# Shortened first sweep of the chunked recurrence, with step-to-bank layout and semaphore offsets adjusted

A Trainium2 kernel in raw Bass, reviewed for correctness before it was run.

## The reference

~~~python
import numpy as np
import jax
import jax.numpy as jnp
def _softmax(x, axis=-1):
    return jax.nn.softmax(x, axis=axis)
def _gelu(x):
    return jax.nn.gelu(x, approximate=True)
def _silu(x):
    return jax.nn.silu(x)
def _sigmoid(x):
    return jax.nn.sigmoid(x)
def _layernorm(x, axis=-1, eps=1e-05):
    m = jnp.mean(x, axis=axis, keepdims=True)
    v = jnp.var(x, axis=axis, keepdims=True)
    return (x - m) / jnp.sqrt(v + eps)
def _scatter_add(tgt, idx, src, axis=0):
    return tgt.at[idx].add(src)
def _segment_sum(src, seg, n):
    return jax.ops.segment_sum(src, seg, n)
kernel_name = 'mk_conv_attn_hybrid_d2_conv_nchw128_r4_a0959e'
def setup_inputs(seed: int=0):
    np.random.seed(seed)
    _w = jnp.asarray
    def _rec_inputs():
        import jax
        import jax.numpy as jnp
        _gk = jax.random.key(seed)
        x = -0.0002422 + 1 * jax.random.normal(jax.random.fold_in(_gk, 1), (32, 32, 16, 25), jnp.float32)
        return x
    x = _rec_inputs()
    def _L0_conv_setup():
        import jax, jax.numpy as jnp
        import numpy as np
        B, CIN, COUT, T, V = (32, 32, 32, 16, 25)
        CB = COUT // 4
        K = 5
        EPS = 1e-05
        def _bn(x, p):
            g, b, m, v = (p[0], p[1], p[2], p[3])
            s = g / jnp.sqrt(v + EPS)
            return x * s[None, :, None, None] + (b - m * s)[None, :, None, None]
        def _c1x1(x, W):
            return jnp.einsum('oc,bctv->botv', W, x)
        def _tconv(x, W, d):
            return jax.lax.conv_general_dilated(x, W[:, :, :, None], window_strides=(1, 1), padding=((2 * d, 2 * d), (0, 0)), rhs_dilation=(d, 1), dimension_numbers=('NCHW', 'OIHW', 'NCHW'))
        key = jax.random.key(seed)
        ks = iter(jax.random.split(key, 40))
        def adj(k):
            r = jax.random.uniform(k, (V, V))
            a = jnp.minimum(((r < 0.12) | (r.T < 0.12)).astype(jnp.float32) + jnp.eye(V, dtype=jnp.float32), 1.0)
            return a / jnp.maximum(a.sum(axis=1, keepdims=True), 1e-06)
        def bnp(k, c):
            k1, k2, k3, k4 = jax.random.split(k, 4)
            return jnp.stack([1.0 + 0.1 * jax.random.normal(k1, (c,)), 0.1 * jax.random.normal(k2, (c,)), 0.1 * jax.random.normal(k3, (c,)), jax.random.uniform(k4, (c,), minval=0.5, maxval=1.5)])
        def w(k, shape, fan_in):
            return jax.random.normal(k, shape) * (1.0 / np.sqrt(fan_in))
        inp = {'x': jax.random.normal(next(ks), (B, CIN, T, V), dtype=jnp.float32), 'A_learned': jax.random.normal(next(ks), (V, V), dtype=jnp.float32), 'A_flat': adj(next(ks)), 'A_intra': adj(next(ks)), 'A_inter': adj(next(ks)), 'Wgc': w(next(ks), (COUT, CIN), CIN), 'bn_gc': bnp(next(ks), COUT), 'Wb1': w(next(ks), (CB, COUT), COUT), 'bn_b1': bnp(next(ks), CB), 'Wt1': w(next(ks), (CB, CB, K), CB * K), 'bn_t1': bnp(next(ks), CB), 'Wb2': w(next(ks), (CB, COUT), COUT), 'bn_b2': bnp(next(ks), CB), 'Wt2': w(next(ks), (CB, CB, K), CB * K), 'bn_t2': bnp(next(ks), CB), 'Wb3': w(next(ks), (CB, COUT), COUT), 'bn_b3': bnp(next(ks), CB), 'bn_p3': bnp(next(ks), CB), 'Wb4': w(next(ks), (CB, COUT), COUT), 'bn_b4': bnp(next(ks), CB)}
        return inp
    _L0_conv_all = _L0_conv_setup()
    _L0_conv_in = {k: v for k, v in _L0_conv_all.items() if k in ('A_learned', 'A_flat', 'A_intra', 'A_inter', 'Wgc', 'bn_gc', 'Wb1', 'bn_b1', 'Wt1', 'bn_t1', 'Wb2', 'bn_b2', 'Wt2', 'bn_t2', 'Wb3', 'bn_b3', 'bn_p3', 'Wb4', 'bn_b4')}
    del _L0_conv_all
    def _L1_attn_setup():
        import jax, jax.numpy as jnp
        import numpy as np
        EMBED_DIM = 32
        GAMMA = 1.0
        B, S = (4, 1024)
        key = jax.random.key(seed)
        ks = jax.random.split(key, 6)
        return {'inputs': jax.random.normal(ks[0], (B, S, EMBED_DIM), dtype=jnp.float32), 'rotation_params': jax.random.normal(ks[1], (EMBED_DIM * EMBED_DIM,), dtype=jnp.float32), 'entangle_params': jax.random.normal(ks[2], (EMBED_DIM * EMBED_DIM,), dtype=jnp.float32), 'Wq': jax.random.normal(ks[3], (EMBED_DIM, EMBED_DIM), dtype=jnp.float32) / np.sqrt(EMBED_DIM), 'Wk': jax.random.normal(ks[4], (EMBED_DIM, EMBED_DIM), dtype=jnp.float32) / np.sqrt(EMBED_DIM), 'Wv': jax.random.normal(ks[5], (EMBED_DIM, EMBED_DIM), dtype=jnp.float32) / np.sqrt(EMBED_DIM)}
    _L1_attn_all = _L1_attn_setup()
    _L1_attn_in = {k: v for k, v in _L1_attn_all.items() if k in ('rotation_params', 'entangle_params', 'Wq', 'Wk', 'Wv')}
    del _L1_attn_all
    def _L1_ffn_setup():
        import jax, jax.numpy as jnp
        import numpy as np
        BN_EPS = 1e-05
        key = jax.random.key(seed)
        k1, k2, k3 = jax.random.split(key, 3)
        B, T, I, H = (16, 512, 32, 32)
        x = jax.random.normal(k1, (B, T, I), dtype=jnp.float32)
        W = jax.random.normal(k2, (H, I), dtype=jnp.float32) * (1.0 / np.sqrt(I))
        V = jnp.linalg.qr(jax.random.normal(k3, (H, H), dtype=jnp.float32))[0]
        gamma = jnp.ones((H,), dtype=jnp.float32)
        beta = jnp.zeros((H,), dtype=jnp.float32)
        return {'x': x, 'W': W, 'V': V, 'gamma': gamma, 'beta': beta}
    _L1_ffn_all = _L1_ffn_setup()
    _L1_ffn_in = {k: v for k, v in _L1_ffn_all.items() if k in ('W', 'V', 'gamma', 'beta')}
    del _L1_ffn_all
    return {'x': x, 'L0_conv_A_learned': _L0_conv_in['A_learned'], 'L0_conv_A_flat': _L0_conv_in['A_flat'], 'L0_conv_A_intra': _L0_conv_in['A_intra'], 'L0_conv_A_inter': _L0_conv_in['A_inter'], 'L0_conv_Wgc': _L0_conv_in['Wgc'], 'L0_conv_bn_gc': _L0_conv_in['bn_gc'], 'L0_conv_Wb1': _L0_conv_in['Wb1'], 'L0_conv_bn_b1': _L0_conv_in['bn_b1'], 'L0_conv_Wt1': _L0_conv_in['Wt1'], 'L0_conv_bn_t1': _L0_conv_in['bn_t1'], 'L0_conv_Wb2': _L0_conv_in['Wb2'], 'L0_conv_bn_b2': _L0_conv_in['bn_b2'], 'L0_conv_Wt2': _L0_conv_in['Wt2'], 'L0_conv_bn_t2': _L0_conv_in['bn_t2'], 'L0_conv_Wb3': _L0_conv_in['Wb3'], 'L0_conv_bn_b3': _L0_conv_in['bn_b3'], 'L0_conv_bn_p3': _L0_conv_in['bn_p3'], 'L0_conv_Wb4': _L0_conv_in['Wb4'], 'L0_conv_bn_b4': _L0_conv_in['bn_b4'], 'L1_attn_rotation_params': _L1_attn_in['rotation_params'], 'L1_attn_entangle_params': _L1_attn_in['entangle_params'], 'L1_attn_Wq': _L1_attn_in['Wq'], 'L1_attn_Wk': _L1_attn_in['Wk'], 'L1_attn_Wv': _L1_attn_in['Wv'], 'L1_ffn_W': _L1_ffn_in['W'], 'L1_ffn_V': _L1_ffn_in['V'], 'L1_ffn_gamma': _L1_ffn_in['gamma'], 'L1_ffn_beta': _L1_ffn_in['beta']}
def reference(x, L0_conv_A_learned, L0_conv_A_flat, L0_conv_A_intra, L0_conv_A_inter, L0_conv_Wgc, L0_conv_bn_gc, L0_conv_Wb1, L0_conv_bn_b1, L0_conv_Wt1, L0_conv_bn_t1, L0_conv_Wb2, L0_conv_bn_b2, L0_conv_Wt2, L0_conv_bn_t2, L0_conv_Wb3, L0_conv_bn_b3, L0_conv_bn_p3, L0_conv_Wb4, L0_conv_bn_b4, L1_attn_rotation_params, L1_attn_entangle_params, L1_attn_Wq, L1_attn_Wk, L1_attn_Wv, L1_ffn_W, L1_ffn_V, L1_ffn_gamma, L1_ffn_beta):
    import jax
    import jax.numpy as jnp
    def _L0_conv_ref(x, A_learned, A_flat, A_intra, A_inter, Wgc, bn_gc, Wb1, bn_b1, Wt1, bn_t1, Wb2, bn_b2, Wt2, bn_t2, Wb3, bn_b3, bn_p3, Wb4, bn_b4):
        import jax, jax.numpy as jnp
        import numpy as np
        B, CIN, COUT, T, V = (32, 32, 32, 16, 25)
        CB = COUT // 4
        K = 5
        EPS = 1e-05
        def _bn(x, p):
            g, b, m, v = (p[0], p[1], p[2], p[3])
            s = g / jnp.sqrt(v + EPS)
            return x * s[None, :, None, None] + (b - m * s)[None, :, None, None]
        def _c1x1(x, W):
            return jnp.einsum('oc,bctv->botv', W, x)
        def _tconv(x, W, d):
            return jax.lax.conv_general_dilated(x, W[:, :, :, None], window_strides=(1, 1), padding=((2 * d, 2 * d), (0, 0)), rhs_dilation=(d, 1), dimension_numbers=('NCHW', 'OIHW', 'NCHW'))
        res = x
        h = CIN // 2
        x = jnp.concatenate([x[:, :h], jnp.einsum('bctv,vw->bctw', x[:, h:], A_flat)], axis=1)
        x = jnp.concatenate([jnp.einsum('bctv,vw->bctw', x[:, :h], A_intra), jnp.einsum('bctv,vw->bctw', x[:, h:], A_inter)], axis=1)
        Al = jnp.abs(A_learned)
        d = jnp.maximum(Al.sum(axis=1), 1e-06) ** (-0.5)
        An = d[:, None] * Al * d[None, :]
        x_agg = jnp.einsum('bctv,vw->bctw', x, An)
        y = jax.nn.relu(_bn(_c1x1(x + x_agg, Wgc), bn_gc))
        b1 = _bn(_tconv(jax.nn.relu(_bn(_c1x1(y, Wb1), bn_b1)), Wt1, 1), bn_t1)
        b2 = _bn(_tconv(jax.nn.relu(_bn(_c1x1(y, Wb2), bn_b2)), Wt2, 2), bn_t2)
        p = jax.nn.relu(_bn(_c1x1(y, Wb3), bn_b3))
        p = jax.lax.reduce_window(p, -jnp.inf, jax.lax.max, (1, 1, 3, 1), (1, 1, 1, 1), ((0, 0), (0, 0), (1, 1), (0, 0)))
        b3 = _bn(p, bn_p3)
        b4 = _bn(_c1x1(y, Wb4), bn_b4)
        out = jnp.concatenate([b1, b2, b3, b4], axis=1)
        return jax.nn.relu(out + res)
    def _L1_attn_ref(inputs, rotation_params, entangle_params, Wq, Wk, Wv):
        import jax, jax.numpy as jnp
        import numpy as np
        EMBED_DIM = 32
        GAMMA = 1.0
        B, S = (4, 1024)
        D = EMBED_DIM
        rot = rotation_params.reshape(D, -1)
        ent = entangle_params.reshape(D, -1)
        rotated = jnp.einsum('bsd,de->bse', inputs, rot)
        entangled = jnp.einsum('bsd,de->bse', inputs, ent)
        Q = jnp.einsum('bsd,ed->bse', rotated, Wq)
        K = jnp.einsum('bsd,ed->bse', entangled, Wk)
        V = jnp.einsum('bsd,ed->bse', inputs, Wv)
        q2 = jnp.sum(Q * Q, axis=-1)
        k2 = jnp.sum(K * K, axis=-1)
        qk = jnp.einsum('bqd,bkd->bqk', Q, K)
        dist2 = q2[:, :, None] + k2[:, None, :] - 2.0 * qk
        scores = jnp.exp(-GAMMA * dist2)
        attn = jax.nn.softmax(scores, axis=-1)
        return jnp.einsum('bqk,bkd->bqd', attn, V)
    def _L1_ffn_ref(x, W, V, gamma, beta):
        import jax, jax.numpy as jnp
        import numpy as np
        BN_EPS = 1e-05
        B, T, H = (x.shape[0], x.shape[1], W.shape[0])
        Wx = jnp.einsum('bti,hi->bth', x, W)
        flat = Wx.reshape(B * T, H)
        mean = jnp.mean(flat, axis=0)
        var = jnp.var(flat, axis=0)
        Wx = ((flat - mean) * jax.lax.rsqrt(var + BN_EPS) * gamma + beta).reshape(B, T, H)
        Vt = V.T
        def step(yt, wx_t):
            yt = jax.nn.sigmoid(wx_t + yt @ Vt)
            return (yt, yt)
        y0 = jnp.zeros((B, H), dtype=Wx.dtype)
        _, ys = jax.lax.scan(step, y0, jnp.swapaxes(Wx, 0, 1))
        return jnp.swapaxes(ys, 0, 1)
    def _gn(v, G=32, eps=1e-05):
        B_, C_, H_, W_ = v.shape
        g = v.reshape(B_, G, C_ // G, H_, W_)
        m = jnp.mean(g, axis=(2, 3, 4), keepdims=True)
        s = jnp.var(g, axis=(2, 3, 4), keepdims=True)
        return ((g - m) / jnp.sqrt(s + eps)).reshape(v.shape)
    def _ln_c(v, eps=1e-06):
        m = jnp.mean(v, axis=1, keepdims=True)
        s = jnp.var(v, axis=1, keepdims=True)
        return (v - m) / jnp.sqrt(s + eps)
    def _ln_t(v, eps=1e-05):
        m = jnp.mean(v, axis=-1, keepdims=True)
        s = jnp.var(v, axis=-1, keepdims=True)
        return (v - m) / jnp.sqrt(s + eps)
    def _to_tokens(v):
        B_, C_, H_, W_ = v.shape
        return v.reshape(B_, C_, H_ * W_).transpose(0, 2, 1)
    def _from_tokens(t, like):
        B_, C_, H_, W_ = like.shape
        return t.transpose(0, 2, 1).reshape(B_, C_, H_, W_)
    x = _L0_conv_ref(x, L0_conv_A_learned, L0_conv_A_flat, L0_conv_A_intra, L0_conv_A_inter, L0_conv_Wgc, L0_conv_bn_gc, L0_conv_Wb1, L0_conv_bn_b1, L0_conv_Wt1, L0_conv_bn_t1, L0_conv_Wb2, L0_conv_bn_b2, L0_conv_Wt2, L0_conv_bn_t2, L0_conv_Wb3, L0_conv_bn_b3, L0_conv_bn_p3, L0_conv_Wb4, L0_conv_bn_b4)
    t = _to_tokens(x)
    t = t + _L1_attn_ref(_ln_t(t), L1_attn_rotation_params, L1_attn_entangle_params, L1_attn_Wq, L1_attn_Wk, L1_attn_Wv)
    t = t + _L1_ffn_ref(_ln_t(t), L1_ffn_W, L1_ffn_V, L1_ffn_gamma, L1_ffn_beta)
    x = _from_tokens(t, x)
    return x
_drawn_inputs = setup_inputs
def setup_inputs(seed=0):
    import zlib
    import numpy as np
    out = dict(_drawn_inputs(seed))
    spreads = {'L1_ffn_gamma': (1.0, 0.587), 'L1_ffn_beta': (0.0, 0.549)}
    factors = {}
    for name, (base, spread) in spreads.items():
        noise = np.random.default_rng([zlib.crc32(name.encode()), seed]).standard_normal(out[name].shape)
        drawn = base * np.exp(spread * noise) if base else spread * noise
        out[name] = jnp.asarray(drawn.astype(out[name].dtype))
    for name, factor in factors.items():
        out[name] = (out[name] * factor).astype(out[name].dtype)
    return out
~~~

## The kernel before

This version passed the check below.

Parts that the change does not touch are left out, as marked.

~~~python
from contextlib import ExitStack
import numpy as np
import concourse.bass as bass
from concourse import mybir
F32 = mybir.dt.float32
BF16 = mybir.dt.bfloat16
I32 = mybir.dt.int32
ALU = mybir.AluOpType
ACT = mybir.ActivationFunctionType
B, C, T, V = 32, 32, 16, 25
N = T * V
NB = 4
G = B // NB
PAIRS = G // 2
P = NB * C
BR, CB, K = 4, C // 4, 5
CH = C // 2
TT, MT = 4, 100
OUTER = (-2, -1, 1, 2)
PAD = 4 * V
EPS = 1e-5
L = 10
NC = N // L
BLOCKS = ((0, 1), (1, 4), (4, 7), (7, 10))
COLS = G * NC
HALF = COLS // 2
FULL = N // P
TAIL = N - FULL * P
TILES = NB * FULL + 1
UNITS = (TILES + 1) // 2
ADDS = NB * (FULL - 1)
PROB = TILES * N
RB = 8
TWO_ONES = float(np.frombuffer(np.uint32(0x3F803F80).tobytes(), np.float32)[0])
ARENA = 12600
MEET = (2.0 ** -18) ** 2
COLUMNS = {}
def _place(at, *entries):
    for name, width in entries:
        COLUMNS[name] = (at, width)
        at += width
    return at
LATE_W = _place(0, ("center", P), ("mean", P), ("wT", P), ("w", P), ("vT", P), ("avg4", P), ("tail_ones", P),
                ("mix", P), ("branch", P), ("taps", 2 * P), ("middle", P), ("rotT", P), ("wqT", P), ("entT", P),
                ("wkT", P), ("wvT", P), ("sel", C))
ALL_W = _place(LATE_W, ("al", MT), ("alT", MT), ("intraT", MT), ("interT", MT), ("flatT", MT), ("ident", P),
               ("bn_g", 3), ("bn_b", 3), ("bn_m", 3), ("bn_v", 3), ("keep", 3), ("pass", 3), ("not_first", 1),
               ("third", 1), ("gamma", 1), ("beta", 1), ("eps", 1), ("ones", C))
def build(nc, x_tok, x, consts, out):
    with ExitStack() as ctx:
        def sb(name, shape, dt=F32):
            return ctx.enter_context(nc.sbuf_tensor(name, shape, dt))
        def sem(name):
            return ctx.enter_context(nc.semaphore(name))
        cst = sb("cst", [P, ALL_W])
        def c_(name, rows=P):
            o, w = COLUMNS[name]
            return cst[0:rows, o:o + w]
        t0 = sb("t0", [P, G, N])
        vst = sb("vst", [P, G, P * FULL + C])
        ka, kb, qa, qb = ([sb(f"{name}{h}", [P, NB, N], BF16) for h in range(2)] for name in ("ka", "kb", "qa", "qb"))
        ul = sb("ul", [P, 2, L, G // 2, NC])
        yb = sb("yb", [P, L + 1, G, NC])
        ys, yd = (sb(name, [P, G, NC])[:, :, :] for name in ("ys", "yd"))
        outs = sb("outs", [P, G, N])
        arena = sb("arena", [P, ARENA])
# ... lines 67 to 72 left out
        ps = ctx.enter_context(nc.psum_tensor("ps", [P, 8, 512], F32))
# ... lines 74 to 78 left out
        def piece(width, dt=F32):
            a = arena[:, cut[0]:cut[0] + width]
            cut[0] += width
            return a if dt == F32 else a.bitcast(dt)
        xks = piece(2 * TT * P).rearrange("p (g n) -> p g n", g=2)
        xk = [xks[:, h, :] for h in range(2)]
# ... lines 85 to 88 left out
        mx, ts = y0, y4
        at_1 = max(cut[0], PROB)
        cut[0] = at_1
        rstd = [piece(N) for _ in range(2)]
# ... lines 93 to 99 left out
        sqk, sqq = sq, rstd
        assert max(cut[0], at_1 + PROB + N) <= ARENA
        prob = [arena[:, o:o + PROB].rearrange("p (k n) -> p k n", k=TILES) for o in (0, at_1)]
        rden = arena[:, at_1 + PROB:at_1 + PROB + N]
# ... lines 104 to 106 left out
        dka, dqa, dkb, dqb = (nc.dram_tensor(name, [G, P, n * N], BF16, kind="Internal").ap()
                              for name, n in (("dka", 4), ("dqa", 4), ("dkb", 2), ("dqb", 2)))
        de = nc.dram_tensor("de", [PAIRS, P, N], BF16, kind="Internal").ap()
        def col(n, w=1, rows=P):
            return small[0:rows, n:n + w]
        rowsum, dmax, dln, dcol = (col(n, 1, MT) for n in range(4))
        bn_ln, bn_r, bn_s, bn_ms, bn_h = (col(4 + 3 * n, 3) for n in range(5))
# ... lines 114 to 116 left out
        S_GC, S_Z, S_POST = 0, 1, 2
        K_AT, Q_AT = (0, 1, 2), (1, 2, 0)
# ... lines 119 to 126 left out
         t0_ready) = (
            sem(n) for n in ("v_mixed", "y0_ready", "mixed", "y_ready", "branched", "zp_ready", "mx_ready",
                             "u_ready", "u_act", "pooled", "tapped", "ts_ready", "t0_ready"))
        (centered, sq_ready, var_done, ln_ready, rstd_ready, xl_ready, kq_done, k1_ready, q1_ready, rk_ready,
         rq_ready, seconds, parts_ready, v_done, v_ready, e_done, es_ready, e_step, e_ready) = (
            sem(n) for n in ("centered", "sq_ready", "var_done", "ln_ready", "rstd_ready", "xl_ready", "kq_done",
                             "k1_ready", "q1_ready", "rk_ready", "rq_ready", "seconds", "parts_ready", "v_done",
                             "v_ready", "e_done", "es_ready", "e_step", "e_ready"))
        (s_done, e1_done, p_ready, part_sum, psum_used, sums_done, vb_ready, pv_done, rden_ready, nrm_ready,
         t1_ready) = (
            sem(n) for n in ("s_done", "e1_done", "p_ready", "part_sum", "psum_used", "sums_done", "vb_ready",
                             "pv_done", "rden_ready", "nrm_ready", "t1_ready"))
        wc_done, wc_ready, centered2, sq2_ready, var2_done, ln2_ready, rs2_ready, wx_done, u2_ready, stat_ready = (
            sem(n) for n in ("wc_done", "wc_ready", "centered2", "sq2_ready", "var2_done", "ln2_ready", "rs2_ready",
                             "wx_done", "u2_ready", "stat_ready"))
        bn_c, bn_pe, bn_act, primed, cmp_c, cmp_pe, flag_ok, added = (
            sem(n) for n in ("bn_c", "bn_pe", "bn_act", "primed", "cmp_c", "cmp_pe", "flag_ok", "added"))
        start_ok = [sem("start_ok0"), sem("start_ok1")]
        seeded = [sem("seeded0"), sem("seeded1")]
        pre = [sem("pre0"), sem("pre1")]
        y_ok = [sem("y_ok0"), sem("y_ok1")]
        CREDIT = 2
        CREDIT1 = 1
        CREDIT_DMA = 16
        OUT_G = 2
        SLOT = HALF
        PRIMED = 3 * SLOT
        PRIME_ORDER = (3, 7, 0, 4, 1, 5, 6, 2)
        LAST_STEP_ADDS = L + 1
        def by_step(t, s):
            return t[:, :, :].rearrange("p g (c s) -> p s (g c)", s=L)[:, bass.ds(s, 1), :].rearrange("p o n -> p (o n)")
        NORM_BANKS = (6, 7)
        LAST_BANKS = {G - 2: (0, 1), G - 1: (2, 3)}
        def step_slot(h, s):
            bank, o = (3, 0) if s == 0 else ((s - 1) // 3, SLOT * ((s - 1) % 3))
            return ps[:, 4 * h + bank, o:o + SLOT]
        def block_of(s):
            return next(n for n, (lo, hi) in enumerate(BLOCKS) if lo <= s < hi)
        def y_half(h, s):
            return yb[:, s, 4 * h:4 * h + 4, :].rearrange("p g c -> p (g c)")
        def apart(eng):
            eng.wait_ge(early_in, 16)
        def tiles(u):
            return 2 * u, min(2 * u + 2, TILES)
        def slot(par, u):
            return (par * UNITS + u) % 2
        ACT_TAPS = (2, 3)
        def tap_input(par, j, k):
            o = PAD + V * OUTER[k] * (j + 1)
            return tap_in[par][j][C * k:C * k + C, :], zp[par][C * j:C * j + C, o:o + N]
        def at(t, g):
            return t[:, bass.ds(g, 1), :].rearrange("p o n -> p (o n)")
        block = ctx.enter_context(nc.Block())
        @block.sync
        def _(sp):
            sp.dma_start(cst[:, LATE_W:], consts[:, LATE_W:]).then_inc(early_in, 16)
            def load_tokens(i):
                sp.dma_start(xks[0:MT], x_tok[2 * i:2 * i + 2].rearrange("g p n -> p g n")).then_inc(x_tok_in, 16)
            def store(i):
                for par in range(2):
                    g = 2 * i + par
                    sp.wait_ge(parts_ready, 2 * g + 2)
                    kpp, qpp = kp[par], qp[par]
                    for scratch, lo, hi, part in (
                            (dka, 0, 2, kpp[:, 0:1].to_broadcast([P, 2, N])),
                            (dka, 2, 4, kpp[:, 1:2].to_broadcast([P, 2, N])),
                            (dqa, 0, 2, qpp[:, 1:3]), (dqa, 2, 4, qpp[:, 1:3]),
                            (dkb, 0, 2, kpp[:, 0:3:2]),
                            (dqb, 0, 2, qpp[:, 0:2])):
                        sp.dma_start(scratch[bass.ds(g, 1), :, N * lo:N * hi].rearrange("o p (s n) -> (o p) s n", n=N),
                                     part).then_inc(kq_stored[par], 16)
                sp.wait_ge(e_ready, i + 1 + CREDIT1)
# ... lines 199 to 281 left out
        def _(act):
# ... lines 283 to 299 left out
            def branches(i):
                for par in range(2):
                    act.wait_ge(branched, 2 * i + par + 1)
                    for lo, hi, f in ((0, 96, ACT.Relu), (96, P, ACT.Identity)):
                        last = nc.scalar.activation(zp[par][lo:hi, PAD:PAD + N], ps[lo:hi, 2 * par, 0:N], f,
                                                    bias=bn_h2[lo:hi, S_Z:S_Z + 1], scale=bn_s2[lo:hi, S_Z:S_Z + 1])
                    last.then_inc(zp_ready, 1)
                for par in range(2):
# ... lines 308 to 337 left out
            def v_and_squares(i):
                for par in range(2):
# ... lines 340 to 343 left out
                    act.wait_ge(e_ready, i + 1)
                    lo, hi = 2 * C * par, 2 * C * (par + 1)
                    nc.scalar.copy(es[lo:hi], ps[lo:hi, 5 + 2 * par, 0:N]).then_inc(es_ready, 1)
            y_relu(0)
            branches(0)
# ... lines 349 to 357 left out
            def inner(g, par, u):
                act.wait_ge(s_done, UNITS * g + u + 1)
                lo, hi = tiles(u)
                o = 2 * slot(par, u)
                nc.scalar.activation(prob[par][:, lo:hi, :], ps[:, o:o + hi - lo, 0:N], ACT.Exp,
                                     scale=2.0).then_inc(e1_done, 1)
            def outer(g, par, u):
                act.wait_ge(e1_done, UNITS * g + u + 1)
                lo, hi = tiles(u)
                p = prob[par][:, lo:hi, :]
                nc.scalar.activation(p, p, ACT.Exp).then_inc(p_ready, 1)
            def norm2(g, step, banks=NORM_BANKS):
                if step == 0:
                    act.wait_ge(centered2, g + 1)
                    nc.scalar.activation(sq2, ps[:, banks[0], 0:N], ACT.Square).then_inc(sq2_ready, 1)
                elif step == 1:
                    act.wait_ge(var2_done, g + 1)
                    if g > 0:
                        act.wait_ge(u2_ready, g)
                    nc.scalar.activation(rs2, ps[:, banks[0], 0:N], ACT.Ln, bias=c_("eps")).then_inc(ln2_ready, 1)
                else:
                    act.wait_ge(ln2_ready, g + 1)
                    nc.scalar.activation(rs2, rs2, ACT.Exp, scale=-0.5).then_inc(rs2_ready, 1)
            def weights(g, par):
                since = g if isinstance(g, int) else G
                if since > 1:
                    act.wait_ge(pv_done, g - 1)
                for u in range(UNITS):
# ... lines 386 to 392 left out
                        outer(g - 1, 1 - par, UNITS - 1)
                    if u in (0, 1) and since > 2:
                        norm2(g - 3, u + 1)
                    if u == 4 and since > 1:
                        norm2(g - 2, 0)
            for step, first, end in ((squares, 0, 2), (inverse_roots, 2, 3), (kq_firsts, 3, 5),
                                     (v_and_squares, 5, UNITS)):
                step(PAIRS - 1)
                for u in range(first, end):
                    inner(0, 0, u)
                    if u:
                        outer(0, 0, u - 1)
            for g in range(1, G):
                weights(g, g % 2)
            outer(G - 1, 1, UNITS - 1)
            for step in range(1, 3):
                norm2(G - 3, step)
            for g in (G - 2, G - 1):
                for step in range(3):
                    norm2(g, step, LAST_BANKS[g])
            act.wait_ge(bn_c, 3)
            nc.scalar.activation(lnv, nvar, ACT.Ln, bias=c_("eps"), scale=-1.0).then_inc(bn_act, 1)
            act.wait_ge(bn_act, 1)
            nc.scalar.activation(rsv, lnv, ACT.Exp, scale=-0.5).then_inc(bn_act, 1)
            nc.scalar.preload_act_table_set("sigmoid_and_others")
            def step(h, s):
                nc.scalar.activation(y_half(h, s + 1), step_slot(h, s), ACT.Sigmoid).then_inc(y_ok[h], 1)
            def steps(base):
                for s in range(L):
                    for h in range(2):
                        act.wait_ge(pre[h], base + s)
                        step(h, s)
            for h in range(2):
                act.wait_ge(seeded[h], 1)
                step(h, 0)
            for s in range(1, L):
                for h in range(2):
                    act.wait_ge(pre[h], s)
                    step(h, s)
            act.wait_ge(cmp_c, 1)
            steps(L)
            act.wait_ge(flag_ok, 1)
            with act.If(act.value_load(flag[0:1, 0:1], min_val=0, max_val=1) != 0):
                with act.Fori(0, NC - 1) as k:
                    steps(2 * L + L * k)
        @block.vector
        def _(dve):
            count = [0]
            def link(ins, s=dve_c, c=count):
                c[0] += 1
                ins.then_inc(s, 1)
                dve.wait_ge(s, c[0])
            dve.wait_ge(early_in, 16)
            dve.wait_ge(abs_done, 1)
            link(nc.vector.tensor_scalar(dmax, rowsum, 1e-6, None, ALU.max))
            dve.wait_ge(act_c, 4)
            link(nc.vector.tensor_scalar(dd, c_("ident", MT)[:, 0:MT], dcol, None, ALU.mult))
            dve.wait_ge(pe_c, 1)
            link(nc.vector.scalar_tensor_tensor(out=ia, in0=ps[0:MT, 2, 0:MT], scalar=dcol,
                                                in1=c_("ident", MT)[:, 0:MT], op0=ALU.mult, op1=ALU.add))
            dve.wait_ge(pe_c, 3)
            nc.vector.tensor_copy(mlo[:, 0, :], ps[0:MT, 2, 0:MT])
            link(nc.vector.tensor_copy(t2, ps[0:MT, 3, 0:MT]))
            dve.wait_ge(pe_c, 4)
            nc.vector.tensor_copy(mlo[:, 1, :], ps[0:MT, 0, 0:MT]).then_inc(mlo_ready, 1)
            link(nc.vector.tensor_tensor(bn_s, bn_r, c_("bn_g"), ALU.mult))
            link(nc.vector.tensor_tensor(bn_ms, bn_s, c_("bn_m"), ALU.mult))
            link(nc.vector.tensor_tensor(bn_h, c_("bn_b"), bn_ms, ALU.subtract))
            link(nc.vector.tensor_tensor(bn_h2, bn_h, c_("keep"), ALU.mult))
            link(nc.vector.tensor_tensor(bn_s, bn_s, c_("keep"), ALU.mult))
            link(nc.vector.tensor_tensor(bn_s2, bn_s, c_("pass"), ALU.add))
            dve.wait_ge(pe_c, 6)
            nc.vector.tensor_copy(aq[:, 0, :], ps[:, 6, 0:P])
            nc.vector.tensor_copy(aq[:, 1, :], ps[:, 7, 0:P]).then_inc(prep_done, 1)
            dve.wait_ge(zeroed, 4)
            def y_copy(i):
                for par in range(2):
                    dve.wait_ge(v_mixed, 2 * i + par + 1)
                    nc.vector.tensor_copy(y0[par], ps[:, 2 * par, 0:N]).then_inc(y0_ready, 1)
            def tap_inputs(i):
                for par in range(2):
# ... lines 474 to 476 left out
                    nc.vector.tensor_tensor(mx[par][64:96, :], z[64:96, PAD - V:PAD - V + N],
                                            z[64:96, PAD + V:PAD + V + N], ALU.max).then_inc(mx_ready, 1)
                    for j in range(2):
                        for k in range(len(OUTER)):
# ... lines 481 to 484 left out
                    mid = z[64:96, PAD:PAD + N]
                    nc.vector.tensor_tensor(mid, mid, mx[par][64:96, :], ALU.max).then_inc(pooled, 1)
            def add_x(i):
                for par in range(2):
# ... lines 489 to 533 left out
            def add_tiles(g, par, u):
                dve.wait_ge(p_ready, UNITS * g + u + 1)
                for t in range(*tiles(u)):
# ... lines 537 to 540 left out
                    if k == 1:
                        a = prob[par][:, t - 1, :]
                    else:
                        a = dst
                        dve.wait_ge(part_sum, ADDS * g + (FULL - 1) * b + k - 1)
                    nc.vector.tensor_tensor(dst, a, prob[par][:, t, :], ALU.add).then_inc(part_sum, 1)
            def reciprocals(g, first=False):
                dve.wait_ge(sums_done, g + 1)
                if first:
                    for h in range(2):
                        dve.wait_ge(kq_stored[h], 96 * PAIRS + CREDIT_DMA)
                else:
                    dve.wait_ge(nrm_ready, g)
                nc.vector.reciprocal(rden, ps[:, 5, 0:N]).then_inc(rden_ready, 1)
            def quotient(g, first=False):
                dve.wait_ge(pv_done, g + 1)
                dve.wait_ge(rden_ready, g + 1)
                if not first:
                    dve.wait_ge(t1_ready, g)
                nc.vector.tensor_tensor(nrm, ps[:, 4, 0:N], rden, ALU.mult).then_inc(nrm_ready, 1)
# ... lines 561 to 572 left out
            def attend(g, par):
                since = g if isinstance(g, int) else G
                if since > 1:
                    dve.wait_ge(psum_used, g - 1)
                for u in range(UNITS - 1):
# ... lines 578 to 580 left out
                    if since > 0 and u == 2:
                        reciprocals(g - 1, first=since == 1)
                    if since > 2 and u == 2:
                        stats(g - 3)
                    if since > 0 and u == 4:
                        quotient(g - 1, first=since == 1)
                        residual(g - 1)
            for g in range(G):
                attend(g, g % 2)
            project2(G - 3)
            stats(G - 3)
            reciprocals(G - 1)
            project2(G - 2, LAST_BANKS[G - 2])
            quotient(G - 1)
            residual(G - 1)
            stats(G - 2)
            project2(G - 1, LAST_BANKS[G - 1])
            stats(G - 1)
            bc = [0]
            def blink(ins):
                link(ins, bn_c, bc)
            dve.wait_ge(stat_ready, G)
            blink(nc.vector.bn_aggr(mv, stat[:, :, :].rearrange("p g s -> p (g s)")))
            blink(nc.vector.scalar_tensor_tensor(out=mv[:, 1:2], in0=mv[:, 0:1], scalar=mv[:, 0:1], in1=mv[:, 1:2],
                                                 op0=ALU.mult, op1=ALU.add))
            nc.vector.memset(yb[:, 0, :, :], 0.0)
            dve.wait_ge(bn_pe, 1)
            nc.vector.tensor_copy(tot, ps[:, 2, 0:2]).then_inc(bn_pe, 1)
            dve.wait_ge(bn_pe, 2)
            blink(nc.vector.scalar_tensor_tensor(out=nvar, in0=tot[:, 0:1], scalar=tot[:, 0:1], in1=tot[:, 1:2],
                                                 op0=ALU.mult, op1=ALU.subtract))
            dve.wait_ge(bn_act, 2)
            blink(nc.vector.tensor_tensor(scl, rsv, c_("gamma"), ALU.mult))
            blink(nc.vector.scalar_tensor_tensor(out=nshf, in0=tot[:, 0:1], scalar=scl, in1=c_("beta"),
                                                 op0=ALU.mult, op1=ALU.subtract))
            def seed(h, n):
                lo, hi = BLOCKS[n]
                bank = 4 * h + (3, 0, 1, 2)[n]
                nc.vector.tensor_scalar(ps[:, bank, 0:SLOT * (hi - lo)],
                                        ul[:, h, lo:hi, :, :].rearrange("p s g c -> p (s g c)"),
                                        scl, nshf, ALU.mult, ALU.subtract).then_inc(seeded[h], 1)
            def chain(h, base):
                dve.wait_ge(y_ok[h], base)
                nc.vector.tensor_copy(yb[:, 0, 4 * h:4 * h + 4, 1:NC],
                                      yb[:, L, 4 * h:4 * h + 4, 0:NC - 1]).then_inc(start_ok[h], 1)
            for n in range(len(BLOCKS)):
                for h in range(2):
                    dve.wait_ge(primed, 1 + PRIME_ORDER.index(4 * h + (3, 0, 1, 2)[n]))
                    seed(h, n)
            for n in range(len(BLOCKS) - 1):
                for h in range(2):
                    dve.wait_ge(y_ok[h], BLOCKS[n][1])
                    seed(h, n)
            for h in range(2):
                chain(h, L)
            nc.vector.tensor_copy(ys, yb[:, L, :, :]).then_inc(cmp_c, 1)
            for h in range(2):
                seed(h, len(BLOCKS) - 1)
            def add_residual(base):
                for j in range(L - 1):
                    for h in range(2):
                        dve.wait_ge(y_ok[h], base + j + 1)
                    nc.vector.tensor_tensor(by_step(outs, j), by_step(t0, j),
                                            yb[:, j + 1, :, :].rearrange("p g c -> p (g c)"),
                                            ALU.add).then_inc(added, 1)
                for h in range(2):
                    dve.wait_ge(y_ok[h], base + L)
                    nc.vector.tensor_tensor(by_step(outs[:, 4 * h:4 * h + 4, :], L - 1),
                                            by_step(t0[:, 4 * h:4 * h + 4, :], L - 1),
                                            y_half(h, L), ALU.add).then_inc(added, 1)
            add_residual(L)
            dve.wait_ge(cmp_c, 1)
            nc.vector.tensor_tensor(yd, yb[:, L, :, :], ys, ALU.subtract).then_inc(cmp_c, 1)
            dve.wait_ge(cmp_c, 2)
            nc.vector.tensor_tensor(ys, yd, yd, ALU.mult).then_inc(cmp_c, 1)
            dve.wait_ge(cmp_c, 3)
            nc.vector.tensor_scalar(yd, ys, MEET, None, ALU.is_le, ALU.add, accum_out=okc).then_inc(cmp_c, 1)
            dve.wait_ge(cmp_pe, 1)
            nc.vector.tensor_scalar(flag[0:1, 0:1], ps[0:1, 7, 0:1], float(P * COLS), None,
                                    ALU.not_equal).then_inc(flag_ok, 1)
            dve.wait_ge(flag_ok, 1)
            with dve.If(dve.value_load(flag[0:1, 0:1], min_val=0, max_val=1) != 0):
                dve.wait_ge(primed, len(PRIME_ORDER) + 1)
                with dve.Fori(0, NC - 1) as k:
                    for h in range(2):
                        chain(h, 2 * L + L * k)
                        for n in range(len(BLOCKS)):
                            seed(h, n)
                for h in range(2):
                    dve.wait_ge(y_ok[h], 2 * L + L * (NC - 1))
                dve.wait_ge(out_done, 16 * (G // OUT_G))
                add_residual(2 * L + L * (NC - 2))
        @block.tensor
        def _(pe):
            mm_ = nc.tensor.matmul
            for s in (v_ready, es_ready):
                pe.sem_inc(s, CREDIT)
            pe.sem_inc(e_ready, CREDIT1)
            pe.wait_ge(dve_c, 2)
            mm_(ps[0:MT, 2, 0:MT], t2, dd, start=True, stop=True).then_inc(pe_c, 1)
            pe.wait_ge(dve_c, 3)
            mm_(ps[0:MT, 2, 0:MT], c_("intraT", MT), ia, start=True, stop=True).then_inc(pe_c, 1)
            mm_(ps[0:MT, 3, 0:MT], c_("interT", MT), ia, start=True, stop=True).then_inc(pe_c, 1)
            pe.wait_ge(dve_c, 4)
            mm_(ps[0:MT, 0, 0:MT], c_("flatT", MT), t2, start=True, stop=True).then_inc(pe_c, 1)
            pe.wait_ge(late_in, 16)
            mm_(ps[:, 6, 0:P], c_("rotT"), c_("wqT"), start=True, stop=True).then_inc(pe_c, 1)
            mm_(ps[:, 7, 0:P], c_("entT"), c_("wkT"), start=True, stop=True).then_inc(pe_c, 1)
            pe.wait_ge(mlo_ready, 1)
            def mix_v(i):
                pe.wait_ge(x_tok_in, 16 * i + 16)
                for par in range(2):
                    if not isinstance(i, int):
                        pe.wait_ge(zp_ready, 2 * i + par - 1)
                    for tt in range(TT):
                        for h in range(2):
                            o = P * tt + NB * CH * h
                            last = mm_(ps[NB * CH * h:NB * CH * (h + 1), 2 * par, MT * tt:MT * tt + MT],
                                       xk[par][0:MT, o:o + NB * CH], mlo[:, h, :], start=True, stop=True,
                                       skip_group_check=True)
                    last.then_inc(v_mixed, 1)
            def mix_c(i):
                for par in range(2):
                    pe.wait_ge(y0_ready, 2 * i + par + 1)
                    if not isinstance(i, int):
                        pe.wait_ge(ts_ready, 2 * i + par - 1)
# ... lines 707 to 772 left out
            def scores(g, par, u):
                if u >= 2 or not isinstance(g, int) or g > 0:
                    pe.wait_ge(e1_done, UNITS * g + u - 1)
                for t in range(*tiles(u)):
                    bank = 2 * slot(par, u) + t % 2
                    if t < TILES - 1:
                        blocks = [(0, t // FULL, P * (t % FULL), P)]
                    else:
                        blocks = [(C * b, b, N - C, C) for b in range(NB)]
                    for row, b, o, keys in blocks:
                        for kk, qq, rows, first in ((ka, qa, P, True), (kb, qb, 96, False)):
                            last = mm_(ps[row:row + keys, bank, 0:N],
                                       kk[par][0:rows, b, o:o + keys], qq[par][0:rows, b, :],
                                       start=first, stop=not first, skip_group_check=True)
                last.then_inc(s_done, 1)
            def sums(g, par, first):
                pe.wait_ge(part_sum, ADDS * (g + 1))
                if not first:
                    pe.wait_ge(rden_ready, g)
                for b in range(NB):
# ... lines 793 to 795 left out
            def tail_sums(g, par):
                pe.wait_ge(p_ready, UNITS * (g + 1))
                mm_(ps[:, 5, 0:N], c_("tail_ones"), prob[par][:, TILES - 1, :], start=False, stop=True,
                    skip_group_check=True).then_inc(sums_done, 1)
            def products(g, par, k, first):
                if k == 0:
                    pe.wait_ge(vb_ready, g + 1)
                    if not first:
                        pe.wait_ge(nrm_ready, g)
                pe.wait_ge(p_ready, UNITS * g + (TILES - 1 - FULL + k) // 2 + 1)
                if k == FULL:
                    mm_(ps[:, 4, 0:N], vb[:, par, P * k:P * k + P], prob[par][:, TILES - 1, :], start=False, stop=True,
                        skip_group_check=True).then_inc(pv_done, 1)
                    return
                for b in range(NB):
                    mm_(ps[C * b:C * b + C, 4, 0:N], vb[:, par, P * k + C * b:P * k + C * b + C],
                        prob[par][:, FULL * b + k, :], start=(k == 0), stop=False, skip_group_check=True)
            def center2(g, banks=NORM_BANKS):
                pe.wait_ge(t1_ready, g + 1)
                if banks == NORM_BANKS:
                    pe.wait_ge(ln2_ready, g)
                else:
                    pe.wait_ge(e1_done, UNITS * G - 1)
                mm_(ps[:, banks[0], 0:N], c_("center"), t0[:, g, :], start=True, stop=True).then_inc(centered2, 1)
# ... lines 820 to 827 left out
            PRODUCTS_AT = (1, 2, 4, 5)
            def attend(g, par):
                since = g if isinstance(g, int) else G
                for u in range(UNITS):
                    scores(g, par, u)
                    if since > 0 and u in PRODUCTS_AT:
                        products(g - 1, 1 - par, PRODUCTS_AT.index(u), first=since == 1)
                    if since > 0 and u == 3:
                        sums(g - 1, 1 - par, first=since == 1)
                        tail_sums(g - 1, 1 - par)
                    if since > 1 and u == 4:
# ... lines 839 to 843 left out
            pe.wait_ge(operands_in[0], 96)
            for step, first, end in ((center, 0, 2), (variance, 2, 3), (project_kq, 3, 5), (project_v, 5, UNITS)):
                step(PAIRS - 1)
                for u in range(first, end):
                    scores(0, 0, u)
            pe.wait_ge(v_ready, G + CREDIT)
            pe.wait_ge(es_ready, G + CREDIT)
            for g in range(1, G):
                pe.wait_ge(operands_in[g % 2], 96 * (g // 2 + 1))
                attend(g, g % 2)
            products(G - 1, 1, 0, False)
            center2(G - 2, LAST_BANKS[G - 2])
            project2(G - 2, LAST_BANKS[G - 2])
            sums(G - 1, 1, False)
            tail_sums(G - 1, 1)
            variance2(G - 2, LAST_BANKS[G - 2])
            for k in range(1, FULL + 1):
                products(G - 1, 1, k, False)
            center2(G - 1, LAST_BANKS[G - 1])
            variance2(G - 1, LAST_BANKS[G - 1])
            project2(G - 1, LAST_BANKS[G - 1])
            def prime(bank):
                mm_(ps[:, bank, 0:PRIMED], ka[0][:, 0, 0:P], ka[0][:, 0:2, :].rearrange("p b n -> p (b n)")[:, 0:PRIMED],
                    start=True, stop=True).then_inc(primed, 1)
            pe.wait_ge(bn_c, 2)
            mm_(ps[:, 2, 0:2], c_("avg4"), mv, start=True, stop=True).then_inc(bn_pe, 1)
            pe.wait_ge(nrm_ready, G)
            for bank in PRIME_ORDER[:-1]:
                prime(bank)
            pe.wait_ge(bn_pe, 2)
            prime(PRIME_ORDER[-1])
            def step(h, s):
                mm_(step_slot(h, s), c_("vT"), y_half(h, s), start=False, stop=True,
                    skip_group_check=True).then_inc(pre[h], 1)
            def steps(sweep):
                for s in range(L):
                    for h in range(2):
                        pe.wait_ge(seeded[h], len(BLOCKS) * sweep + block_of(s) + 1)
                        if s == 0:
                            pe.wait_ge(start_ok[h], sweep)
                        else:
                            pe.wait_ge(y_ok[h], L * sweep + s)
                        step(h, s)
            for s in range(1, L):
                for h in range(2):
                    pe.wait_ge(seeded[h], block_of(s) + 1)
                    pe.wait_ge(y_ok[h], s)
                    step(h, s)
            steps(1)
            pe.wait_ge(cmp_c, 4)
            mm_(ps[0:1, 7, 0:1], okc, c_("ones")[:, 0:1], start=True, stop=True).then_inc(cmp_pe, 1)
            pe.wait_ge(flag_ok, 1)
            with pe.If(pe.value_load(flag[0:1, 0:1], min_val=0, max_val=1) != 0):
                prime(7)
                with pe.Fori(0, NC - 1) as k:
                    steps(k + 2)
def _blocks(a, n):
    r, c = a.shape
    m = np.zeros((n * r, n * c), a.dtype)
    for k in range(n):
        m[k * r:k * r + r, k * c:k * c + c] = a
    return m
def _constants(i):
    f = np.float32
    m = np.zeros((P, ALL_W), f)
    def put(name, a):
        o, w = COLUMNS[name]
        a = np.asarray(a)
        assert a.shape[1] == w, name
        m[0:a.shape[0], o:o + w] = a
    put("ident", np.eye(P, dtype=f))
    for name, a in (("al", i["L0_conv_A_learned"]), ("alT", i["L0_conv_A_learned"].T), ("intraT", i["L0_conv_A_intra"].T),
                    ("interT", i["L0_conv_A_inter"].T), ("flatT", i["L0_conv_A_flat"].T)):
        put(name, _blocks(a, TT))
    bn = np.ones((4, P, 3), f)
    bn[:, :, 0] = np.tile(i["L0_conv_bn_gc"], (1, NB))
    for j, name in enumerate(("bn_b1", "bn_b2", "bn_b3", "bn_b4")):
        bn[:, C * j:C * j + C, 1] = np.tile(i["L0_conv_" + name], (1, NB))
    for b in range(NB):
        for j, name in enumerate(("bn_t1", "bn_t2", "bn_p3")):
            bn[:, C * b + CB * j:C * b + CB * j + CB, 2] = i["L0_conv_" + name]
# ... lines 925 to 933 left out
    put("gamma", np.tile(i["L1_ffn_gamma"], NB)[:, None])
    put("beta", np.tile(i["L1_ffn_beta"], NB)[:, None])
# ... lines 936 to 970 left out
    put("avg4", np.tile(np.eye(C, dtype=f) / NB, (NB, NB)))
    return m
def kernel(**inputs):
    import concourse.bacc as bacc
# ... lines 975 to 981 left out
    args = [nc.dram_tensor(k, a.shape, F32, kind="ExternalInput").ap() for k, a in arrays.items()]
    out = nc.dram_tensor("out", (G, P, N), F32, kind="ExternalOutput").ap()
    build(nc, *args, out)
    got = run_bass_kernel_spmd(nc, [arrays], core_ids=[0]).results[0]["out"]
    return got.reshape(B, C, T, V)
~~~

## The change

The recurrence over 400 tokens runs as 40 chunks of 10 steps. A first sweep from zero only supplies start states for the second sweep, and a comparison of chunk ends decides whether the remaining sweeps are needed. The change starts the first sweep at step 1 instead of step 0, which saves one PE-to-ACT round trip on the serial path. Steps 0 and 1 now share one PSUM bank per half, so that step 1 is the first block seeded, and every `y_ok` and `pre` count that includes the first sweep drops by `SKIP`.

~~~diff
--- before.py
+++ after.py
@@ -20,9 +20,10 @@
 PAD = 4 * V
 EPS = 1e-5
 L = 10
 NC = N // L
-BLOCKS = ((0, 1), (1, 4), (4, 7), (7, 10))
+BLOCKS = ((0, 2), (2, 5), (5, 8), (8, 10))
+SKIP = 1
 COLS = G * NC
 HALF = COLS // 2
 FULL = N // P
 TAIL = N - FULL * P
@@ -157,10 +158,13 @@
             return t[:, :, :].rearrange("p g (c s) -> p s (g c)", s=L)[:, bass.ds(s, 1), :].rearrange("p o n -> p (o n)")
         NORM_BANKS = (6, 7)
         LAST_BANKS = {G - 2: (0, 1), G - 1: (2, 3)}
         def step_slot(h, s):
-            bank, o = (3, 0) if s == 0 else ((s - 1) // 3, SLOT * ((s - 1) % 3))
+            bank, o = (3, SLOT * s) if s < 2 else ((s - 2) // 3, SLOT * ((s - 2) % 3))
             return ps[:, 4 * h + bank, o:o + SLOT]
+        def step_slots(h, lo, hi):
+            bank, o = (3, SLOT * lo) if lo < 2 else ((lo - 2) // 3, 0)
+            return ps[:, 4 * h + bank, o:o + SLOT * (hi - lo)]
         def block_of(s):
             return next(n for n, (lo, hi) in enumerate(BLOCKS) if lo <= s < hi)
         def y_half(h, s):
             return yb[:, s, 4 * h:4 * h + 4, :].rearrange("p g c -> p (g c)")
@@ -423,19 +427,19 @@
                         act.wait_ge(pre[h], base + s)
                         step(h, s)
             for h in range(2):
                 act.wait_ge(seeded[h], 1)
-                step(h, 0)
-            for s in range(1, L):
+                step(h, SKIP)
+            for s in range(SKIP + 1, L):
                 for h in range(2):
-                    act.wait_ge(pre[h], s)
+                    act.wait_ge(pre[h], s - SKIP)
                     step(h, s)
             act.wait_ge(cmp_c, 1)
-            steps(L)
+            steps(L - SKIP)
             act.wait_ge(flag_ok, 1)
             with act.If(act.value_load(flag[0:1, 0:1], min_val=0, max_val=1) != 0):
                 with act.Fori(0, NC - 1) as k:
-                    steps(2 * L + L * k)
+                    steps(2 * L - SKIP + L * k)
         @block.vector
         def _(dve):
             count = [0]
             def link(ins, s=dve_c, c=count):
@@ -612,12 +616,11 @@
             dve.wait_ge(bn_act, 2)
             blink(nc.vector.tensor_tensor(scl, rsv, c_("gamma"), ALU.mult))
             blink(nc.vector.scalar_tensor_tensor(out=nshf, in0=tot[:, 0:1], scalar=scl, in1=c_("beta"),
                                                  op0=ALU.mult, op1=ALU.subtract))
-            def seed(h, n):
-                lo, hi = BLOCKS[n]
-                bank = 4 * h + (3, 0, 1, 2)[n]
-                nc.vector.tensor_scalar(ps[:, bank, 0:SLOT * (hi - lo)],
+            def seed(h, n, first=0):
+                lo, hi = max(BLOCKS[n][0], first), BLOCKS[n][1]
+                nc.vector.tensor_scalar(step_slots(h, lo, hi),
                                         ul[:, h, lo:hi, :, :].rearrange("p s g c -> p (s g c)"),
                                         scl, nshf, ALU.mult, ALU.subtract).then_inc(seeded[h], 1)
             def chain(h, base):
                 dve.wait_ge(y_ok[h], base)
@@ -625,15 +628,15 @@
                                       yb[:, L, 4 * h:4 * h + 4, 0:NC - 1]).then_inc(start_ok[h], 1)
             for n in range(len(BLOCKS)):
                 for h in range(2):
                     dve.wait_ge(primed, 1 + PRIME_ORDER.index(4 * h + (3, 0, 1, 2)[n]))
-                    seed(h, n)
+                    seed(h, n, SKIP)
             for n in range(len(BLOCKS) - 1):
                 for h in range(2):
-                    dve.wait_ge(y_ok[h], BLOCKS[n][1])
+                    dve.wait_ge(y_ok[h], BLOCKS[n][1] - SKIP)
                     seed(h, n)
             for h in range(2):
-                chain(h, L)
+                chain(h, L - SKIP)
             nc.vector.tensor_copy(ys, yb[:, L, :, :]).then_inc(cmp_c, 1)
             for h in range(2):
                 seed(h, len(BLOCKS) - 1)
             def add_residual(base):
@@ -647,9 +650,9 @@
                     dve.wait_ge(y_ok[h], base + L)
                     nc.vector.tensor_tensor(by_step(outs[:, 4 * h:4 * h + 4, :], L - 1),
                                             by_step(t0[:, 4 * h:4 * h + 4, :], L - 1),
                                             y_half(h, L), ALU.add).then_inc(added, 1)
-            add_residual(L)
+            add_residual(L - SKIP)
             dve.wait_ge(cmp_c, 1)
             nc.vector.tensor_tensor(yd, yb[:, L, :, :], ys, ALU.subtract).then_inc(cmp_c, 1)
             dve.wait_ge(cmp_c, 2)
             nc.vector.tensor_tensor(ys, yd, yd, ALU.mult).then_inc(cmp_c, 1)
@@ -662,15 +665,15 @@
             with dve.If(dve.value_load(flag[0:1, 0:1], min_val=0, max_val=1) != 0):
                 dve.wait_ge(primed, len(PRIME_ORDER) + 1)
                 with dve.Fori(0, NC - 1) as k:
                     for h in range(2):
-                        chain(h, 2 * L + L * k)
+                        chain(h, 2 * L - SKIP + L * k)
                         for n in range(len(BLOCKS)):
                             seed(h, n)
                 for h in range(2):
-                    dve.wait_ge(y_ok[h], 2 * L + L * (NC - 1))
+                    dve.wait_ge(y_ok[h], 2 * L - SKIP + L * (NC - 1))
                 dve.wait_ge(out_done, 16 * (G // OUT_G))
-                add_residual(2 * L + L * (NC - 2))
+                add_residual(2 * L - SKIP + L * (NC - 2))
         @block.tensor
         def _(pe):
             mm_ = nc.tensor.matmul
             for s in (v_ready, es_ready):
@@ -881,14 +884,14 @@
                         pe.wait_ge(seeded[h], len(BLOCKS) * sweep + block_of(s) + 1)
                         if s == 0:
                             pe.wait_ge(start_ok[h], sweep)
                         else:
-                            pe.wait_ge(y_ok[h], L * sweep + s)
+                            pe.wait_ge(y_ok[h], L * sweep - SKIP + s)
                         step(h, s)
-            for s in range(1, L):
+            for s in range(SKIP + 1, L):
                 for h in range(2):
                     pe.wait_ge(seeded[h], block_of(s) + 1)
-                    pe.wait_ge(y_ok[h], s)
+                    pe.wait_ge(y_ok[h], s - SKIP)
                     step(h, s)
             steps(1)
             pe.wait_ge(cmp_c, 4)
             mm_(ps[0:1, 7, 0:1], okc, c_("ones")[:, 0:1], start=True, stop=True).then_inc(cmp_pe, 1)
~~~

## The check

The check is the build for the chip, then a run in the instruction-level simulator with its race detector on. The run must end, and the outputs must be finite and agree with the reference within bounds. The ways it can end:

A. it passes
B. a data race: two accesses to the same memory (SBUF, PSUM or DRAM) that nothing orders, a PSUM bank conflict among them
C. a semaphore race: a wait that different increments can meet, or an increment or clear that is not ordered with a wait and can change what the wait sees
D. deadlock or hang: instructions wait on each other for ever, whether the build finds the cycle, the simulator stops, or the run times out
E. NaN or inf turns up in an output or on the way
F. wrong values: finite, but they differ from the reference by more than the check allows
G. a read of memory that was never written or still holds another tile's data, or an access out of bounds
H. the build refuses the kernel: no space, an operand or instruction that the hardware rules do not allow, or a check of the builder such as low-precision accumulation
I. the chip stops the program with an error

## The review, before the run

**PSUM layout.** `HALF` is 8·40/2 = 160, so `SLOT` is 160.
- `step_slot` puts steps 0 and 1 in bank 3 at columns 0 and 160. Steps 2–4 go in bank 0, 5–7 in bank 1, and 8–9 in bank 2 at columns 0 and 160.
- `step_slots` gives the same places for `BLOCKS` (0,2), (2,5), (5,8), (8,10). The widest is 480 columns, which fits a bank and equals `PRIMED`, so every accumulating column has its written-bit set.
- `seed(h, 0, SKIP)` writes only column 160 onward, from `ul[:, h, 1:2]`. Slot 0 keeps priming data, but nothing reads it before the next `seed(h, 0)` covers both slots.
- The bank tuple `(3, 0, 1, 2)[n]` in the priming wait still matches.

**ACT against PE (`pre`).** In sweep 0, PE runs steps 2..9, which is 8 increments. Step s gives count s−1, and ACT waits `s - SKIP`. In sweep 1, step s gives 8+s+1 = 9+s, and ACT waits `L - SKIP + s`. In loop trip k it is 19+10k+s, which agrees with `steps(2 * L - SKIP + L * k)`.

**PE against ACT (`y_ok`).** Sweep 0 yields 9 increments, and step s brings the count to s. PE's step s needs s−1 and waits `s - SKIP`. In sweep m it needs 10m−1+s, which is the new wait. Subtraction on a loop expression already occurs in `2 * i + par - 1`.

**Seeds and bank reuse.** Reseeding block n waits `BLOCKS[n][1] - SKIP` = 1, 4, 7. These are exactly the counts after steps 1, 4 and 7, the last ACT reads of those banks. Block 3 is reseeded after `chain(h, L - SKIP)`, at count 9. Meanwhile PE and ACT are in other banks. `seeded` still rises by four per sweep, so `len(BLOCKS) * sweep + block_of(s) + 1` holds.

**Two steps in one bank.** PE writes step 1 beside step 0 only after `y_ok` shows that ACT finished reading step 0. The seed of both came earlier on DVE. No two engines can be in that bank together.

**Bank 7 comparison.** The flag matmul clears bits there after `cmp_c` reaches 4, when sweep 1 is over. `prime(7)` restores all 480 columns before the loop's seeds, which wait `primed`.

**`yb`.** Row 1 is not written in sweep 0, and nothing reads it there. PE's first read is row 2, written by `step(h, SKIP)`. Row 0 is first read in sweep 1, after the memset and `chain`. `ys` is copied before ACT may overwrite row L, through `act.wait_ge(cmp_c, 1)`.

**Residual.** Base 9 makes step j of sweep 1 count 10+j, and the last count is 19. After the loop the total is 19+390 and the base is 19+380, both as coded. `added` still rises 11 per pass, as `LAST_STEP_ADDS` states.

**Deadlock.** Sweep 0 on ACT needs only `seeded` and `pre`, and DVE has issued all the first seeds before it waits on `y_ok`. In sweep 1, DVE queues the last seeds before `add_residual`. No cycle appears.

**Numerics.** Nine contractions remain before the compared end. With V orthogonal and sigmoid slope at most 1/4, the RMS difference is at most about 0.55·2^-18. Typical slopes near 0.19 give roughly 2e-7 against the 2^-18 = 3.8e-6 threshold. If one element misses, the fallback runs. Chunk 0 is no longer exact in sweep 0, but it is exact in sweep 1, and 39 more sweeps make chunk 39 exact. That is just enough.

**Least trust.** The convergence test has less margin, and a miss would enter the rarely used fallback, whose store side is not shown. Its visible counts close. An unshown wait on `y_ok` or `pre` would be the other risk.

Chances: A 90%, B 2%, C 1%, D 2%, E 0.5%, F 3%, G 0.5%, H 0.5%, I 0.5%.

Forecast: A.

## The result

The version passed the check. It also gave the right result on a Trainium2 chip.

## An earlier try

An earlier version of this change failed with a data race:

~~~text
PsumBankConflict: PSUM bank conflict (core 0): Activation READ(ps) and the earlier DVE WRITE(ps) both use PSUM bank 3, partitions 0-31, and nothing orders them: the earlier instruction is DVE instruction #271 and engine Activation is only synchronized with DVE instructions through #263. Two engines may not access one 2048-byte PSUM bank within the same 32-partition quadrant at the same time, reads included and whether or not their bytes overlap (here partitions 0-127 on DVE and 0-127 on Activation): the bank is one single-ported RAM per partition and the hardware does not arbitrate. On trn2 the NEFF runs to completion and NRT reports TRAINIUM_NC_ERROR_TYPE_PSUM_COLLISION (NRT_EXEC_COMPLETED_WITH_ERR, code 1004), a colliding read can return corrupted data and a colliding Activation or DVE write is mostly dropped; measured for every pairing of a PE write, an Activation read or write and a DVE read or write in one block, clean across quadrants and across banks. Order the two with a semaphore wait, or put them on different banks. (neuron-cc's scheduler fences such pairs, in a pass concourse does not run; Tile serializes the accesses to each PSUM bank.)
[cut]
~~~

From that version to this one:

~~~diff
--- before.py
+++ after.py
@@ -15,19 +15,19 @@
 P = NB * C
 BR, CB, K = 4, C // 4, 5
 CH = C // 2
 TT, MT = 4, 100
 OUTER = (-2, -1, 1, 2)
 PAD = 4 * V
 EPS = 1e-5
 L = 10
 NC = N // L
-BLOCKS = ((0, 1), (1, 2), (2, 5), (5, 8), (8, 10))
+BLOCKS = ((0, 2), (2, 5), (5, 8), (8, 10))
 SKIP = 1
 COLS = G * NC
 HALF = COLS // 2
 FULL = N // P
 TAIL = N - FULL * P
 TILES = NB * FULL + 1
 UNITS = (TILES + 1) // 2
 ADDS = NB * (FULL - 1)
 PROB = TILES * N
@@ -611,34 +611,32 @@
             dve.wait_ge(bn_pe, 1)
             nc.vector.tensor_copy(tot, ps[:, 2, 0:2]).then_inc(bn_pe, 1)
             dve.wait_ge(bn_pe, 2)
             blink(nc.vector.scalar_tensor_tensor(out=nvar, in0=tot[:, 0:1], scalar=tot[:, 0:1], in1=tot[:, 1:2],
                                                  op0=ALU.mult, op1=ALU.subtract))
             dve.wait_ge(bn_act, 2)
             blink(nc.vector.tensor_tensor(scl, rsv, c_("gamma"), ALU.mult))
             blink(nc.vector.scalar_tensor_tensor(out=nshf, in0=tot[:, 0:1], scalar=scl, in1=c_("beta"),
                                                  op0=ALU.mult, op1=ALU.subtract))
-            def seed(h, n):
-                lo, hi = BLOCKS[n]
+            def seed(h, n, first=0):
+                lo, hi = max(BLOCKS[n][0], first), BLOCKS[n][1]
                 nc.vector.tensor_scalar(step_slots(h, lo, hi),
                                         ul[:, h, lo:hi, :, :].rearrange("p s g c -> p (s g c)"),
                                         scl, nshf, ALU.mult, ALU.subtract).then_inc(seeded[h], 1)
             def chain(h, base):
                 dve.wait_ge(y_ok[h], base)
                 nc.vector.tensor_copy(yb[:, 0, 4 * h:4 * h + 4, 1:NC],
                                       yb[:, L, 4 * h:4 * h + 4, 0:NC - 1]).then_inc(start_ok[h], 1)
-            for n in range(1, len(BLOCKS)):
+            for n in range(len(BLOCKS)):
                 for h in range(2):
-                    dve.wait_ge(primed, 1 + PRIME_ORDER.index(4 * h + (3, 0, 1, 2)[n - 1]))
-                    seed(h, n)
-            for h in range(2):
-                seed(h, 0)
-            for n in range(1, len(BLOCKS) - 1):
+                    dve.wait_ge(primed, 1 + PRIME_ORDER.index(4 * h + (3, 0, 1, 2)[n]))
+                    seed(h, n, SKIP)
+            for n in range(len(BLOCKS) - 1):
                 for h in range(2):
                     dve.wait_ge(y_ok[h], BLOCKS[n][1] - SKIP)
                     seed(h, n)
             for h in range(2):
                 chain(h, L - SKIP)
             nc.vector.tensor_copy(ys, yb[:, L, :, :]).then_inc(cmp_c, 1)
             for h in range(2):
                 seed(h, len(BLOCKS) - 1)
             def add_residual(base):
@@ -877,27 +875,27 @@
                 prime(bank)
             pe.wait_ge(bn_pe, 2)
             prime(PRIME_ORDER[-1])
             def step(h, s):
                 mm_(step_slot(h, s), c_("vT"), y_half(h, s), start=False, stop=True,
                     skip_group_check=True).then_inc(pre[h], 1)
             def steps(sweep):
                 for s in range(L):
                     for h in range(2):
-                        pe.wait_ge(seeded[h], len(BLOCKS) * sweep + block_of(s))
+                        pe.wait_ge(seeded[h], len(BLOCKS) * sweep + block_of(s) + 1)
                         if s == 0:
                             pe.wait_ge(start_ok[h], sweep)
                         else:
                             pe.wait_ge(y_ok[h], L * sweep - SKIP + s)
                         step(h, s)
             for s in range(SKIP + 1, L):
                 for h in range(2):
-                    pe.wait_ge(seeded[h], block_of(s))
+                    pe.wait_ge(seeded[h], block_of(s) + 1)
                     pe.wait_ge(y_ok[h], s - SKIP)
                     step(h, s)
             steps(1)
             pe.wait_ge(cmp_c, 4)
             mm_(ps[0:1, 7, 0:1], okc, c_("ones")[:, 0:1], start=True, stop=True).then_inc(cmp_pe, 1)
             pe.wait_ge(flag_ok, 1)
             with pe.If(pe.value_load(flag[0:1, 0:1], min_val=0, max_val=1) != 0):
                 prime(7)
                 with pe.Fori(0, NC - 1) as k:
~~~

## Which parts matter

Each of these was run through the same check:

- the change without its part at lines 629 to 635 (from `seed(h, n)`) of the kernel before: deadlocked ("DeadlockException: Deadlock detected! / simulate(): machine quiescent with 14 timeline(s) still parked — deadlock: /   core 0 I-1502: parked on SemWait { wait: SyncWait { sync_type: semaphore, id: 185, ant_name: Some("y_ok0"), wait_mode: sem_ge_imm, wait_value: Some(10), wait_reg: None }, receive_overhead_ns: 7 }")
- the change without its part at lines 670 to 890 (from `dve.wait_ge(y_ok[h], 2 * L + L * (NC - 1))`) of the kernel before: read memory that it had not written, or went out of bounds ("RuntimeError: Attempt to read data for sbuf tensor yb (id: 18) accessed memory that's uninitialized")

## Why

**Bank sharing in the first sweep.** `step_slot` now puts steps 0 and 1 in one bank per half: bank 3 for h = 0 and bank 7 for h = 1. ACT starts with `step(h, SKIP)`, reading columns 160–319, once `act.wait_ge(seeded[h], 1)` is met. This version is safe because the pair forms one block, (0, 2). `seed(h, 0, SKIP)` is the only write to that bank among the DVE's first seeds, and the DVE's next one follows `dve.wait_ge(y_ok[h], BLOCKS[n][1] - SKIP)`, that is y_ok ≥ 1, which ACT raises when its read is done.

The earlier try decides this place. Its BLOCKS began (0, 1), (1, 2). It seeded blocks 1 to 4 for both halves, eight seeds, and then ran `seed(h, 0)` with no wait on `y_ok`. That ninth seed wrote columns 0–159 of bank 3 while ACT could be reading columns 160–319. The tool names bank 3 and DVE #271 against #263. The gap of eight fits the first and ninth seeds if each seed takes one number and the waits take none. Disjoint columns do not help: the "PSUM — Partial Sum Buffer" page of the Trainium skill gives the rule per bank and quadrant.

**Skip on the ACT counts.** Sweep 0 raises `y_ok` nine times, so the chain must wait for 9. The run without the part at lines 629 to 635 restored `chain(h, L)` and deadlocked on y_ok0 ≥ 10. In DVE order, that wait stands before the copy that raises `cmp_c`. In ACT order, the tenth increment is step 0 of sweep 1, behind `act.wait_ge(cmp_c, 1)`. PE's step 0 of sweep 1 also waits for `start_ok`, which the chain raises. So DVE waits for ACT's tenth increment, and ACT waits for a DVE instruction after the chain. The reseed waits restored in the same run, 2, 5 and 8, lie within nine increments and do not cause this stop.

**Skip on the PE side.** ACT first writes `yb` row 2, and PE's first step is `SKIP + 1`, which reads row 2. The run without the part at lines 670 to 890 restored `range(1, L)`. PE's step 1 then needs only seeded ≥ 1 and y_ok ≥ 1, and reads row 1, which nothing has written in sweep 0. This fits the tool's uninitialised `yb`, though the message names neither engine nor row. That run also restored the other PE offset and the two final DVE ones, so it does not test those singly.

**Written-bits.** `prime` covers 480 columns, more than the 320 now used in banks 3 and 7. DVE seeds leave the bits alone, so `start=False` matmuls add to the seed. The comparison matmul clears the bits of bank 7's first quadrant, sets only column 0's again, and `prime(7)` sets those of its 480 columns before the fallback's seeds.

**Later counts.** By hand, sweep 1 ends at y_ok = 19 and trip k of the loop starts from 19 + 10k, as `2 * L - SKIP + L * k` says. PE waits for y_ok of 10m − 1 + s in sweep m for s ≥ 1; its step 0 waits on `start_ok`. `pre` stands one lower at the end of each sweep, since PE runs eight steps in sweep 0; step s of sweep m raises it to 10m − 1 + s, which is what ACT waits for. Sweep 1 makes chunk 0 exact, and 39 trips bring exactness to chunk 39, with no sweep to spare.

**Not settled.** Nothing shown says whether the flag sent any run into the fallback, so its counts rest on reading. How close the chunk ends come to `MEET`, and the time saved, are not shown either.

## On a chip

The result states that the chip gave the right output, so no fault showed on the path that run took. No output shown tells whether that run entered the `If` fallback. The convergence flag depends on the engine's sigmoid values, which the Trainium skill page "ScalarE: Activation LUTs" describes as table approximations (40 ULP budget), so a run on other inputs may take another path.

## The review in hindsight

The forecast was right. The step that decided it was working the semaphore values out in numbers: nine `y_ok` increments in sweep 0, reseed waits of 1, 4 and 7, and 10m−1+s on PE. The two runs with parts left out broke around these offsets and around the first row PE reads, which the review also had: "PE's first read is row 2, written by `step(h, SKIP)`."

It also closed the place where the earlier try failed. It noted that block 0's seed writes only from column 160 and that the reseed waits for "exactly the counts after steps 1, 4 and 7, the last ACT reads of those banks."

One point of emphasis and one gap remain, both small. Its paragraph "Two steps in one bank" argues for sweep 1, PE against ACT; the sharper pair was DVE's seed against ACT's first read in sweep 0, which it settled only in passing, and it put the least trust elsewhere. And its bound of 0.55·2^-18 is on the RMS difference, while `ALU.is_le` against `MEET` tests every element, so the bound alone does not show that the flag passes. It did say that a miss goes to the fallback.

## What to carry to other kernels

When two stages of a pipeline are moved into one PSUM bank, list every engine's access to that bank again; separate columns do not separate engines, and a write that needed no wait in its own bank may need one now. When one stage is dropped from a first pass, recount every wait on that semaphore in all engines and all later passes: one stale total can stop the chain that would have raised it. Check too which buffer rows the dropped stage used to write, and that no reader still starts there.
